# A change to a kernel

A Trainium2 kernel in raw Bass. Each change is traced through the code before it is run; then its result is given, and at the end why.

## The kernel

This version passes the check below. Parts that the changes do not touch are left out, as marked.

~~~python
from contextlib import ExitStack
import itertools
import math
import concourse.bass as bass
from concourse import mybir
F32 = mybir.dt.float32
F16 = mybir.dt.float16
BF16 = mybir.dt.bfloat16
I32 = mybir.dt.int32
U32 = mybir.dt.uint32
ALU = mybir.AluOpType
ACT = mybir.ActivationFunctionType
AX = mybir.AxisListType.X
N = 3125
NE = 100000
D = 256
R = 4
L = 4
TN = 125
T = N // TN
GD = 5
GPT = TN // GD
W = TN * R
# ... lines 24 to 26 left out
FIVE = 5
# ... lines 28 to 40 stand in the diff
MAGIC = 12582912.0
BATCH = 4
GB = 4
XHS = 4
RT = 4
N_ZX = 23
# ... lines 47 to 66 stand in the diff
rroot xn xh_hi xh_lo xh_iota xh rxt xnt lg sm2 rexp sel rpos posd pos_made fc cnt_mm bi_made ti_made b2
xbt_mm xbt up gl hh hl dn ybv idx y_last v_own out prep gld eg tab w cp""".split()
# ... lines 69 to 78 left out
    def did(self, instruction):
        instruction.then_inc(self.sem, 1)
        self.n += 1
    def then(self):
        self.e.wait_ge(self.sem, self.n)
# ... lines 84 to 92 left out
def batch(b):
    return range(RT * b, min(RT * b + RT, T))
class Near:
# ... lines 96 to 109 left out
        self.first = [sum(self.groups[:g]) for g in range(self.G + 1)]
        self.nodes = [between(TN * t, TN, 128 * i - HEAD, 128 * i + 128) for t, i in self.of_tile]
        self.part = [between(GD * g, GD, 128 * j - HEAD, 128 * j + 128) if j else (0, GD) for g, j in self.slots]
# ... lines 113 to 128 left out
        self.table = [[[0.0] * self.NK for _ in range(128)] for _ in range(NV)]
        self.heads = []
# ... lines 131 to 149 left out
        return sum(1 for i in range(b + 1) if self.maker(i) == self.maker(b))
# ... lines 151 to 170 left out
    def steps(self):
        TD, T_ = self.TD, T
        order = self.order = []
        self.done, self.place, self.pair_of, self.pair_after = [], {}, {}, {}
# ... lines 175 to 192 left out
        def run(engine, cost, at=0.0):
            time[engine] = max(time[engine], time["pe"], at) + cost
            return time[engine]
# ... lines 196 to 207 left out
        def follow(what, l, n):
# ... lines 209 to 275 left out
            elif what == "wsplit":
# ... lines 277 to 284 stand in the diff
                counted[n] = run("act", 0.6) + 0.2
# ... lines 286 to 296 left out
        def load_inverse(t):
            before = t - 1 if t not in (0, TD) else None
            if t in inverse and t not in loaded and (before is None or (0, before) in kind_last):
                order.append(("inv", 0, t))
# ... lines 301 to 307 stand in the diff
            return (before[1] >= 0 and before not in went
                    or what == "ra5" and n >= 3 and ("ra6", n - 3) not in went
                    or what == "ra5" and n >= XHS and went.get(("rs", n - XHS), 1e9) + 6.0 > time["pe"])
        def route(what, n):
# ... lines 312 to 442 left out
        for l in range(L):
# ... lines 444 to 454 left out
            def pick(margin):
# ... lines 456 to 461 left out
                if (q < self.NCH and rows.get(q, 1e9) + 6 * slack <= now and made.get((l, q // 5), 1e9) + slack <= now
                        and (far_pair is not None or free(l, "far") + 6 * slack <= now) and (l or tallied > q)):
                    t, first = self.of_tile[q]
# ... lines 465 to 477 left out
                if l == 0 and s < self.P and hot[s] + slack <= now and one[s // 4] + slack <= now:
                    g, j = self.slots[s]
                    t = g // GPT
                    if (t < 2 or dense >= T_ * (t - 1)) and (j or unit_at() <= now):
# ... lines 482 to 489 left out
                        if s == self.first[g + 1]:
                            follow("block", 0, g)
                            if g % GPT == GPT - 1:
                                built[t] = unit_ready["block", g] + 0.1
# ... lines 494 to 499 stand in the diff
                    if t == TD or (counted.get(t - 1, 1e9) <= now and (
# ... lines 501 to 575 left out
class Memory:
    def __init__(self, nc, ctx, c):
        def sb(name, shape, dt):
            return ctx.enter_context(nc.sbuf_tensor(f"n_{name}", shape, dt))
        def dram(name, shape, dt):
            return nc.dram_tensor(f"n_{name}", shape, dt).ap()
# ... lines 582 to 592 stand in the diff
        raf = self.raf = BIG[:, 0:50 * W].bitcast(F32)
        free = BIG[:, 50 * W:FR1]
        self.xps = tuple(BIG[:, FR1 + i * 2 * T * D:FR1 + (i + 1) * 2 * T * D].rearrange(
            "p (a c) -> p a c", a=2) for i in (1, 0))
        xpf = self.xpf = BIG[:, FR1:FR1 + 4 * T * D].bitcast(F32)
# ... lines 598 to 602 left out
        self.X = sb("X", [128, T, D], F32)
# ... lines 604 to 623 left out
        tabs = sb("tabs", [128, 4224], F32)
# ... lines 625 to 637 left out
        self.VS = tabs[:, 0:2 * c.PT * 128]
# ... lines 639 to 653 stand in the diff
        self.SF = raf[0:TN, 2400:3200]
# ... lines 655 to 670 left out
        self.off = small[:, 288:288 + c.NK].bitcast(I32)
        self.rows = sb("rows", [128, 2], I32)
# ... lines 673 to 679 left out
        self.nt = sb("nt", [128, 4, T], F32)
        self.ni = sb("ni", [128, 2, T], I32)
        self.sc = sb("sc", [128, 6, 4], F32)
        self.mv0 = sb("mv0", [128, T, 2], F32)
# ... lines 684 to 686 left out
        self.scale = self.si[:, 1, :].bitcast(F32)
# ... lines 688 to 690 left out
        self.WRS = sb("WRS", [128, 2, E8], F32)
# ... lines 692 to 698 stand in the diff
        self.mvr = route[:, 208:216].rearrange("p (j w) -> p j w", w=2)
# ... lines 700 to 706 stand in the diff
        self.SEL = sb("SEL", [128, 2, E8], BF16)
# ... lines 708 to 717 left out
        self.FSC = sb("FSC", [128, 2, E8], F32)
        self.bc = sb("bc", [128, 5, E8], F32)
        self.bt = xpf[0:1, 2 * NB * E8:2 * NB * E8 + 4 * NB].rearrange("p (k b) -> p k b", k=4)
        self.b8 = xpf[0:1, 0:NB * E8].rearrange("p (b e) -> p b e", e=E8)
        self.bi = xpf[0:1, NB * E8:2 * NB * E8].rearrange("p (b e) -> p b e", e=E8)
# ... lines 723 to 728 stand in the diff
        self.YB = raf[:, 4096:4096 + YS * D].rearrange("p (b d) -> p b d", b=YS)
        self.idh = sb("idh", [128, 128], F16)
    def bank(self, b, a=0, n=512, p=128):
        return self.PS[0:p, 512 * b + a:512 * b + a + n]
# ... lines 733 to 738 stand in the diff
        return (a["W1"][j].rearrange("(k p) h -> p k h", p=128) if j < E8
                else a["W2"][j - E8].rearrange("(m p) o -> p m o", p=128))
def edge_rows(d):
    return d.rearrange("(p e) -> p e", e=NE // TN)
def prep_sync(e, a, c, m, s):
    for p, n in ROWS:
        e.dma_start(m.DST[p:n], edge_rows(a["dst"])[p:n]).then_inc(s["dst"], 16)
    for p, n in ROWS:
        e.dma_start(m.ETY[p:n], edge_rows(a["etype"])[p:n]).then_inc(s["ety"], 16)
# ... lines 748 to 752 left out
    e.dma_start(m.EV[2 * NE:2 * NE + 2 * PADE].rearrange("(p e) -> p e", p=128),
                m.PAD.rearrange("p e w -> p (e w)")).then_inc(s["ev"], 16)
def prep_scalar(e, a, c, m, s):
    for p, n in ROWS:
        e.dma_start(m.SRC[p:n], edge_rows(a["src"])[p:n]).then_inc(s["src"], 16)
    for p, n in ROWS:
        e.dma_start(m.X[p:n, :, :], a["x"].rearrange("(k p) d -> p k d", p=TN)[p:n]).then_inc(s["x_in"], 16)
    for w, d in enumerate((a["lng"], a["lnb"])):
        e.dma_start(m.GAB[:, w, :, :].rearrange("p l d -> p (l d)"),
                    d.rearrange("l d -> (l d)").partition_broadcast(128)).then_inc(s["consts"], 16)
# ... lines 763 to 772 stand in the diff
    k.did(e.memset(m.rest, 0.0))
    k.did(e.memset(m.XT[:, :, :, :], 0.0))
# ... lines 775 to 781 stand in the diff
        k.did(e.memset(os[:, :, 126:128], 0.0))
    k.did(e.iota(m.EOF[:, :], [[CAP, E8]], base=0, channel_multiplier=0, allow_small_or_imprecise_dtypes=True))
# ... lines 784 to 790 left out
    k.did(e.affine_select(out=m.ident[:, :], in_=m.ident[:, :], compare_op=ALU.not_equal, fill=1.0, base=0,
                          pattern=[[-1, 128]], channel_multiplier=1))
    k.did(e.affine_select(out=m.idh[:, :], in_=m.idh[:, :], compare_op=ALU.not_equal, fill=1.0, base=0,
                          pattern=[[-1, 128]], channel_multiplier=1))
    k.did(e.affine_select(out=m.PRE[:, :], in_=m.ALL1[:, :], compare_op=ALU.is_gt, fill=0.0, base=0,
                          pattern=[[1, 128]], channel_multiplier=-1))
# ... lines 797 to 808 left out
        ins = e.matmul(m.PS[:, at:at + n], m.ONF, m.HM[:, at:at + n], start=True, stop=True)
# ... lines 810 to 813 left out
def rsqrt(e, q, m, var, out, times=1.0, plus=EPS):
    p, n = var.shape
    v, mh, t = (m.nt[0:p, i, 0:n] for i in range(3))
    q.did(e.tensor_scalar(v, var, times, plus, ALU.mult, ALU.add))
    q.did(e.tensor_scalar(mh, var, -0.5 * times, -0.5 * plus, ALU.mult, ALU.add))
    q.then()
    q.did(e.tensor_single_scalar(m.ni[0:p, 0, 0:n], v.bitcast(I32), 1, ALU.logical_shift_right))
    q.then()
    q.did(e.tensor_scalar(m.ni[0:p, 1, 0:n], m.ni[0:p, 0, 0:n], -1.0, float(0x5F3759DF), ALU.mult, ALU.add))
    y = m.ni[0:p, 1, 0:n].bitcast(F32)
    for i in range(3):
        q.then()
        if n == 1:
            q.did(e.scalar_tensor_tensor(t, y, mh, y, ALU.mult, ALU.mult))
        else:
            q.did(e.tensor_tensor(t, y, y, ALU.mult))
            q.then()
            q.did(e.tensor_tensor(t, t, mh, ALU.mult))
        q.then()
        new = out if i == 2 else m.nt[0:p, 3, 0:n]
        q.did(e.scalar_tensor_tensor(new, t, 1.5, y, ALU.add, ALU.mult))
        y = new
def prep_vector(e, q, a, c, m, s, flag):
# ... lines 837 to 857 left out
    e.scalar_tensor_tensor(m.EVS[:, :, 0], m.DST, 100.0, m.KF, ALU.mult, ALU.add).then_inc(s["keys"], 1)
# ... lines 859 to 868 left out
    e.tensor_tensor(m.off[:, :], m.cn[:, 2, :], m.tb[:, 1, :], ALU.add).then_inc(s["off"], 1)
    e.wait_ge(s["x_in"], 32)
    for t in range(T):
        q.did(e.bn_stats(m.bs0[0:TN, t, :], m.X[0:TN, t, :]))
# ... lines 873 to 889 stand in the diff
    q.then()
    tests(e, q, c, m, s)
    e.wait_ge(s["flag_pe"], 1)
    e.tensor_scalar(flag, m.bank(0, 0, 1, 1), 0.5, None, ALU.is_lt).then_inc(s["flag"], 1)
# ... lines 894 to 913 left out
    e.tensor_reduce(m.fl[:, 0:1], m.bd[:, :, :].rearrange("p a b -> p (a b)"), AX, ALU.add).then_inc(s["bad"], 1)
def scales_near(e, q, m, s):
# ... lines 916 to 928 left out
    q.did(e.tensor_scalar(m.si[:, 1, :], m.si[:, 0, :], -1.0, float(268 << 23), ALU.mult, ALU.add))
    q.did(e.tensor_scalar(m.si[:, 2, :], m.si[:, 0, :], float(-(14 << 23)), None, ALU.add))
# ... lines 931 to 937 stand in the diff
    e.wait_ge(s["rows_near"], 16 * c.PT)
    e.wait_ge(s["rows_far"], 16 * c.NG)
# ... lines 940 to 955 left out
def inverse_in(e, c, m, s, l, n):
    if l == 0:
        t, k = n, int(n >= c.TD)
        e.wait_ge(s["ind"], 32 * c.inv_count[t])
        before = t - c.TD * k
# ... lines 961 to 969 left out
def inverse_there(e, c, s, l, f):
# ... lines 971 to 974 left out
    else:
# ... lines 976 to 986 stand in the diff
# ... lines 987 to 989 left out
# ... lines 990 to 995 stand in the diff
                e.wait_ge(s["ind"], 32 * (c.inv_count[i] - 1))
            for p, n in ROWS:
# ... lines 998 to 1000 left out
        elif what == "load":
            lt, t = i // (5 * TD), c.tile_of(i // (5 * TD), i // 5 % TD)
            group = c.groups_of(lt, i // 5 % TD)[i % 5]
            before = c.load_after[i]
# ... lines 1005 to 1051 left out
        elif what == "zx":
            row = ZROWS * ZN * i
            n = min(ZN, (DUMMY + 128 - row) // ZROWS)
# ... lines 1055 to 1061 stand in the diff
            e.wait_ge(s["wst"], 3 * T)
# ... lines 1063 to 1070 left out
    e.wait_ge(s["ti_made"], 1)
    for i in range(XHS):
        e.wait_ge(s[f"scat{i}"], 32 * len(range(i, T, XHS)))
    for b in range(NB):
        if b >= 4:
            e.wait_ge(s["xbt_mm"], b - 3)
            e.wait_ge(s["idx"], b - 3)
        if b == 2:
            e.dma_start(m.W2HL[:, 8192:10240], m.WHL[12]).then_inc(s["whl2"], 16)
# ... lines 1080 to 1096 stand in the diff
    TD = c.TD
    e.wait_ge(s["gp_tr"], 1)
    for i in range(0, 2 * c.PT, 4):
        n = 128 * min(4, 2 * c.PT - i)
        e.wait_ge(s["gp_tr"], i // 4 + 1)
# ... lines 1102 to 1108 stand in the diff
            for p in range(n):
                ins = e.activation(os[:, p, 0:TN], m.io[:, 0:TN], ACT.Abs, bias=c.node(m, 4 * i + p), scale=-1.0)
# ... lines 1111 to 1119 left out
        elif what == "block":
# ... lines 1121 to 1126 left out
            rows = m.RA[:, at:at + 5, :].rearrange("p a b -> p (a b)").rearrange("p (k q) -> p k q", q=W)
# ... lines 1128 to 1145 left out
        elif what == "wsplit":
# ... lines 1147 to 1149 left out
            e.activation(m.WH[:, l % 2, 0].rearrange("p h r o -> p (h r o)"), m.WS[l][0], ACT.Copy,
                         scale=m.ws[:, l:l + 1]).then_inc(s["whi"], 1)
# ... lines 1152 to 1199 left out
def experts_scalar(e, a, c, m, s):
    e.wait_ge(s["ti_made"], 1)
    regs = [[[e.alloc_register(f"bs_{w}_{g}_{i}") for i in range(GB)] for g in range(2)] for w in range(2)]
    def expert(b, w):
        return e.snap(regs[w][b // GB % 2][b % GB], min_val=0, max_val=(E8 - 1) * (1, 4)[w])
# ... lines 1205 to 1210 left out
    for b in range(NB):
# ... lines 1212 to 1217 left out
        if b >= 2:
            e.wait_ge(s["hl"], b - 1)
        scale, bias = expert(b, 0), expert(b, 1)
        for k in range(4):
            ins = e.activation(m.H[:, b % 2, 128 * k:128 * k + 128], m.bank(b % 3, 128 * k, 128), ACT.Gelu,
                               bias=m.B1T[:, bass.ds(bias + k, 1)], scale=m.FSC[:, 0, bass.ds(scale, 1)])
        ins.then_inc(s["gl"], 1)
        e.wait_ge(s["gl"], b + 1)
        if b >= 3:
# ... lines 1227 to 1236 stand in the diff
    for what, l, i in c.order:
# ... lines 1238 to 1244 stand in the diff
                e.wait_ge(s["chunk"], g - GS + 1)
            e.indirect_dma_start(m.GR[:, g % GS, :], None, m.XD[l % 2][:, :],
                                 bass.IndirectOffsetOnAxis(ap=m.SIDX[:, i:i + 1], axis=0)
                                 ).then_inc(s[f"row{g % GS}"], 16)
        elif what == "ra7":
            if i == T - 1:
                e.wait_ge(s["a_free"], 20 * TD)
                e.iota(m.bi, [[1, NB], [0, E8]], base=0, channel_multiplier=0, allow_small_or_imprecise_dtypes=True
# ... lines 1253 to 1258 stand in the diff
                e.wait_ge(s["zx_out"], 16 * N_ZERO)
# ... lines 1260 to 1269 stand in the diff
    q.did(e.bn_aggr(m.mv[0:TN, 2 * k:2 * k + 2], m.bst[0:TN, k, :]))
    q.then()
    e.tensor_scalar(m.ve[0:TN, k:k + 1], m.mv[0:TN, 2 * k + 1:2 * k + 2], EPS, None, ALU.add).then_inc(ready, 1)
def far_prep(e, q, c, m, s):
    rel, mod = (m.GP[:, c.PT:c.NK, 0:128, w] for w in range(2))
    fc, src = m.FQ[:, 0], m.FQ[:, 1]
# ... lines 1276 to 1288 left out
    e.tensor_copy(m.SIDX[:, :], m.bank(3, 0, c.NCH)).then_inc(s["sx"], 1)
# ... lines 1290 to 1300 stand in the diff
    q.did(e.tensor_reduce(m.mxw[:, 16:17], m.B1T[:, :], AX, ALU.max, apply_absolute_value=True))
    e.wait_ge(s["pool_const"], N_CONST)
    e.wait_ge(s["vs"], math.ceil(c.PT / 2))
# ... lines 1304 to 1309 stand in the diff
            at = c.columns_of(i)
            e.tensor_scalar(m.OC[i % S][:, at], m.io[:, at], m.VS[:, i:i + 1], None, ALU.is_equal).then_inc(s["oc"], 1)
        elif what == "os" and c.maker(i) == "v":
            n = min(4, c.P - 4 * i)
            slots_free(e, s, i)
            src = m.VS[:, c.PT * 128 + 4 * i:c.PT * 128 + 4 * i + n]
            e.tensor_tensor(m.OS[i % 3][:, 0:n, 0:TN], m.io[:, 0:TN].unsqueeze(1).broadcast_to([128, n, TN]),
                            src.unsqueeze(2).broadcast_to([128, n, TN]), ALU.is_equal).then_inc(s["os_v"], 1)
# ... lines 1318 to 1335 left out
        elif what == "fl":
            hi, lo = (m.SH[i % 2 if l else 0][:, part, :, :, 0:TN] for part in range(2))
# ... lines 1338 to 1366 left out
        elif what == "low":
            t = c.done[i][1]
            hi, lo = m.halves(l + 1, t)
# ... lines 1370 to 1380 left out
        elif what == "split":
            n = 512 if i < E8 else 256
            src = m.stg[i % 2].rearrange("p (k h) -> p k h", h=n)
            hi, lo = (m.HL.rearrange("p (k a h) -> p k a h", a=2, h=n)[:, :, b, :] for b in range(2))
            e.wait_ge(s["split_hi"], i + 1)
            e.scalar_tensor_tensor(lo, src, m.fsc[:, i:i + 1], hi, ALU.mult, ALU.subtract).then_inc(s["split_lo"], 1)
        elif what in ("ra", "rr", "ra5", "ra6"):
            route_norms(e, q, c, m, s, what, i)
        elif what == "rc":
            choices(e, q, m, s, i)
# ... lines 1391 to 1404 stand in the diff
    inverse_there(e, c, s, l, f)
    if kind == "dense":
        e.wait_ge(s["a_free"], c.dense_groups(f))
    else:
        e.wait_ge(s["chunk"], c.chunks_done(l, c.done[f][1]))
# ... lines 1410 to 1412 left out
        ins = e.tensor_tensor(m.ST[:, h], m.bank(2 * p + h, 0, W).rearrange("p (n r) -> p r n", r=R),
                              m.INVB[:, k, :].rearrange("p (n r) -> p r n", r=R), ALU.mult)
# ... lines 1415 to 1443 left out
def route_norms(e, q, c, m, s, what, n):
# ... lines 1445 to 1454 left out
        e.tensor_tensor(x, x, m.XO[0:TN, n % 2, :], ALU.add).then_inc(s["x1"], 1)
# ... lines 1456 to 1467 left out
    else:
        e.wait_ge(s["xh_hi"], n + 1)
# ... lines 1470 to 1476 stand in the diff
        return a.unsqueeze(1).broadcast_to([TN, k, E8])
    logits, top, one, two = (m.L8[0:TN, i, 0:k, :] for i in range(4))
    e.wait_ge(s["lg"], batch(b)[-1] + 1)
    if b == 0:
        e.wait_ge(s["fc"], 32)
# ... lines 1482 to 1499 left out
def places(e, q, m, s, b):
    k, tiles = len(batch(b)), slice(RT * b, RT * b + len(batch(b)))
    new, one, two, at = (m.L8[0:TN, i, 0:k, :] for i in (1, 2, 3, 4))
# ... lines 1503 to 1520 left out
    q.did(e.reciprocal(m.PW[0:TN, tiles, 0], m.sm[0:TN, 2, 0:k]))
# ... lines 1522 to 1527 stand in the diff
    todo = [(k, w) for w in range(2) for k in range(c.PT)]
# ... lines 1529 to 1531 left out
        ins.then_inc(s["gp_tr"], 1)
# ... lines 1533 to 1539 stand in the diff
            pair(e, c, m, s, i)
# ... lines 1541 to 1553 left out
            count(e, c, m, s, i)
# ... lines 1555 to 1561 stand in the diff
                    k = 2 * part + h
# ... lines 1563 to 1604 left out
    before = c.unit_before[name]
# ... lines 1606 to 1617 left out
        ins = e.matmul(m.bank(4 + c.unit_of["degree", t], r, 1, TN), counts, one, start=True, stop=True)
    ins.then_inc(s["deg_mm"], 1)
def count(e, c, m, s, q):
    t, first = c.of_tile[q]
# ... lines 1622 to 1626 left out
    ins = e.matmul(m.bank(7, at, c.width[q]), m.ON16[:, :], ow, start=(first == 0), stop=False, skip_group_check=True)
# ... lines 1628 to 1645 left out
def dense_step(e, c, m, s, l, j):
# ... lines 1647 to 1653 left out
        e.wait_ge(s[f"slot{c.slot_of(n)}"], 16 * c.load_count[n])
# ... lines 1655 to 1661 stand in the diff
                           m.RA[0:TN, c.slot_of(n), W * (kk % 5):W * (kk % 5) + W],
                           start=(kk == 0 and part == 0), stop=(kk == T - 1 and part == 1))
    if kk % 5 == 4:
        ins.then_inc(s["a_free"], 1)
def chunk(e, c, m, s, l, q):
    g = c.NCH * l + q
    t, first = c.of_tile[q]
# ... lines 1669 to 1675 left out
        for part in range(2):
# ... lines 1677 to 1735 left out
        e.tensor_tensor(m.X[0:TN, t, :], m.X[0:TN, t, :], m.XO[0:TN, n % 2, :], ALU.add).then_inc(s["x1"], 1)
# ... lines 1737 to 1789 left out
def blocks_vector(e, q, c, m, s, ring):
# ... lines 1791 to 1796 stand in the diff
    q.did(e.tensor_scalar(bq[:, 0, :], bq[:, 0, :], MAGIC, -MAGIC, ALU.add, ALU.add))
# ... lines 1798 to 1801 left out
    e.wait_ge(s["bi_made"], 1)
# ... lines 1803 to 1808 left out
    q.did(e.tensor_reduce(bt[:, 1, :], m.b8, AX, ALU.add))
# ... lines 1810 to 1815 stand in the diff
# ... lines 1816 to 1824 left out
    e.sem_inc(s["ti_made"], 1)
    regs = [[[e.alloc_register(f"bv{c.TD}_{w}_{g}_{i}") for i in range(GB)] for g in range(2)] for w in range(2)]
    def expert(b, w):
        return e.snap(regs[w][b // GB % 2][b % GB], min_val=0, max_val=(E8 - 1) * (1, 256)[w])
    def down_evac(b):
        e.wait_ge(s["dn"], b + 1)
# ... lines 1831 to 1838 stand in the diff
            e.reg_load(wide[b // GB % 2], ti[0:1, 1, b:b + GB])
        if b >= W1S:
            e.wait_ge(s["up"], b - W1S + 1)
        at = e.snap(wide[b // GB % 2][b % GB], min_val=0, max_val=(E8 - 1) * 2048)
        e.tensor_copy(m.W1R[:, b % W1S, :], m.W1HL[:, bass.ds(at, 2048)]).then_inc(s["w1_put"], 1)
# ... lines 1844 to 1847 left out
    for b in range(NB + 2):
        if b < NB:
            if ring and b + W1S - 2 < NB:
                w1_copy(b + W1S - 2)
            if b % GB == 0:
                for w in range(2):
# ... lines 1854 to 1863 stand in the diff
            e.scalar_tensor_tensor(m.HHL[:, b % 3, 1, :], m.H[:, b % 2, :], m.fsc[:, bass.ds(expert(b, 0) + 24, 1)],
                                   m.HHL[:, b % 3, 0, :], ALU.mult, ALU.subtract).then_inc(s["hl"], 1)
        if b >= 2:
            down_evac(b - 2)
def experts(e, c, m, s, n_whl, ring):
    e.wait_ge(s["posd"], c.routes)
    e.matmul(m.bank(6, 280, E8, TN), m.ALL1[0:TN, 0:TN], m.SEL[0:TN, 1, :], start=True, stop=True
             ).then_inc(s["cnt_mm"], 1)
# ... lines 1872 to 1875 left out
    def expert(b):
        return e.snap(regs[b // GB % 2][b % GB], min_val=0, max_val=(E8 - 1) * 2048)
# ... lines 1878 to 1885 left out
    def up(b):
# ... lines 1887 to 1945 left out
        self.order = out
        self.done = []
        self.place = {}
# ... lines 1949 to 2069 left out
        for what in ("rb", "rc", "rd"):
# ... lines 2071 to 2076 left out
        return sum(1 for x in self.done[:f + 1] if x[2] == "dense") * 5
class DenseMemory:
    def __init__(self, nc, ctx, c):
        TD = c.TD
        def sb(name, shape, dt):
            return ctx.enter_context(nc.sbuf_tensor(f"{name}_{TD}", shape, dt))
        def dram(name, shape, dt):
            return nc.dram_tensor(f"s{TD}_{name}", shape, dt).ap()
# ... lines 2085 to 2089 left out
        self.XG = dram("xg", (DUMMY + 128, RW), F16)
        self.WHL = dram("whl", (2 * E8, 128, 2048), F16)
        self.YG = dram("yg", (1 + 2 * N, D), F32)
        self.y_rows = self.YG[1:, :]
        self.AD = dram("a", (TD, 128, T * W), F16)
        BIG = sb("BIG", [128, FR1 + 4 * T * D + 8 * R * D], F16)
# ... lines 2096 to 2098 left out
        self.xps = tuple(BIG[:, FR1 + i * 2 * T * D:FR1 + (i + 1) * 2 * T * D].rearrange(
            "p (a c) -> p a c", a=2) for i in (1, 0))
        xpf = self.xpf = BIG[:, FR1:FR1 + 4 * T * D].bitcast(F32)
# ... lines 2102 to 2104 left out
        self.X = sb("X", [128, T, D], F32)
# ... lines 2106 to 2109 left out
        self.tabs = sb("tabs", [128, 4224], I32)
# ... lines 2111 to 2150 left out
        self.gl = sb("gl", [112, 7], F32)
        self.bs0 = self.ST[:, :, :].rearrange("p a b -> p (a b)")[:, 0:6 * T].rearrange("p (t s) -> p t s", s=6)
        self.mv0 = sb("mv0", [128, T, 2], F32)
# ... lines 2154 to 2157 left out
        self.scale = self.si[:, 1, :].bitcast(F32)
# ... lines 2159 to 2177 left out
        self.XH = fx[:, 1530:3072].bitcast(F16).rearrange("p (b j d) -> p b j d", b=3, j=2)
        self.XB = fx[:, 3072:4100].bitcast(F16).rearrange("p (b d) -> p b d", b=4)
# ... lines 2180 to 2183 left out
        self.sm = sb("sm", [128, 6], F32)
        self.PW = sb("PW", [128, T, 2], F32)
# ... lines 2186 to 2191 left out
        self.ZX = raf[:, 10600:10857].bitcast(F16)
# ... lines 2193 to 2201 left out
        self.FSC = sb("FSC", [128, 2, E8], F32)
# ... lines 2203 to 2205 left out
        self.bt = xpf[0:1, 2 * NB * E8:2 * NB * E8 + 4 * NB].rearrange("p (k b) -> p k b", k=4)
        self.b8 = xpf[0:1, 0:NB * E8].rearrange("p (b e) -> p b e", e=E8)
        self.bi = xpf[0:1, NB * E8:2 * NB * E8].rearrange("p (b e) -> p b e", e=E8)
        self.ti = xpf[0:1, 5632:5632 + 5 * NB].bitcast(I32).rearrange("p (k b) -> p k b", b=NB)
        self.B2F = xpf[:, 0:2048]
        self.IDX = sb("IDX", [128, 4], I32)
# ... lines 2212 to 2214 left out
        self.YB = xpf[:, 5120:5632].rearrange("p (b d) -> p b d", b=2)
        self.idh = xpf[:, 5920:5984].bitcast(F16)
    def bank(self, b, a=0, n=512, p=128):
        return self.PS[0:p, 512 * b + a:512 * b + a + n]
    def two(self, t):
        at = (self.xpf if t < 16 else self.raf)[0:TN, 512 * (t % 16):512 * (t % 16) + 512]
        return at.rearrange("p (j d) -> p j d", j=2)
    def halves(self, l, t):
        return [self.xps[l % 2][0:TN, a, D * t:D * t + D] for a in range(2)]
    def expert(self, a, j):
        return (a["W1"][j].rearrange("(k p) h -> p k h", p=128) if j < E8
                else a["W2"][j - E8].rearrange("(m p) o -> p m o", p=128))
# ... lines 2227 to 2271 left out
    for what, l, i in c.order:
# ... lines 2273 to 2323 left out
        row = e.value_load(m.ti[0:1, 0, b:b + 1], min_val=0, max_val=DUMMY)
# ... lines 2325 to 2357 left out
        rows = m.RA[:, 5 * (t % 2):5 * (t % 2) + 5, :].rearrange("p a b -> p (a b)").rearrange(
            "p (k q) -> p k q", q=W)
# ... lines 2360 to 2364 left out
    for what, l, i in c.order:
# ... lines 2366 to 2421 left out
    def expert(b, w):
        return e.snap(regs[w][b // GB % 2][b % GB], min_val=0, max_val=(E8 - 1) * (1, 4)[w])
# ... lines 2424 to 2438 left out
        scale, bias = expert(b, 0), expert(b, 1)
# ... lines 2440 to 2469 left out
    k.did(e.affine_select(out=m.ident[:, :], in_=m.ident[:, :], compare_op=ALU.not_equal, fill=1.0, base=0,
                          pattern=[[-1, 128]], channel_multiplier=1))
    k.did(e.affine_select(out=m.PRE[:, :], in_=m.ALL1[:, :], compare_op=ALU.is_gt, fill=0.0, base=0,
                          pattern=[[1, 128]], channel_multiplier=-1))
# ... lines 2474 to 2488 left out
    for what, l, i in c.order:
# ... lines 2490 to 2492 left out
        elif what in ("ra2", "ra4"):
# ... lines 2494 to 2516 left out
    e.iota(m.bi, [[1, NB], [0, E8]], base=0, channel_multiplier=0, allow_small_or_imprecise_dtypes=True
           ).then_inc(s["bi_made"], 1)
# ... lines 2519 to 2907 left out
def kernel(**inputs):
# ... lines 2909 to 2914 left out
    for name, short in zip(_INS, _NAMES):
        v = _np.ascontiguousarray(inputs[name])
        arrays[f"in_{name}_dram"] = v
        args[short] = nc.dram_tensor(f"in_{name}_dram", v.shape, _mybir.dt.from_np(v.dtype),
# ... lines 2919 to 2921 left out
    args["table"] = nc.dram_tensor("slot_table", table.shape, F32, kind="ExternalInput").ap()
    args["out"] = nc.dram_tensor("out_0_dram", (N, D), F32, kind="ExternalOutput").ap()
# ... lines 2924 to 2926 left out
~~~

## The check

Each version is built for the chip and then run in the instruction-level simulator with its race detector on. The run must end, and the outputs must be finite and agree with the reference within bounds. A version can fail by a data race, a semaphore race, a deadlock, NaN or inf, wrong values, a read of memory that it has not written, or a refusal by the build. The simulator fills memory that was never written with NaN and refuses most reads of bytes that still belong to an earlier tile.

## Change 1, to the kernel above

~~~diff
--- before.py
+++ after.py
@@ -28,13 +28,14 @@
 S = 12
 E8 = 8
 LOADED = (3, 8, 13, 19)
-YS = 4
+YS = 3
 W1S = 4
 HID = 512
 CAP = 3200
 DUMMY = E8 * CAP
 NB = 56
 RW = 514
+RG = 516
 FR1 = 30 * W + 2048 * E8
 EPS = 1e-5
 NV = 9
@@ -47,20 +48,21 @@
 ZROWS = 96
 ZN = 5
 N_ZERO = math.ceil((DUMMY + 128) / ZROWS / ZN)
+ZERO_FROM, ZERO_STEP = 50, 4
 ROWS = (0, 112), (112, TN)
 HEAD = 32
 SIGMA = 4.0
 NH = NE // HEAD
 PADE = 4096
-PREP = """dst src ety heads hd keys ev table off rows_near rows_far rel bad flag_pe flag x_in consts scales ln
+PREP = """dst src ety heads hd keys ev table off rows_near rows_far rel bad flag_pe flag x_in consts scales norm ln
 hi0 xp xd0 pool_const v_own b1 fc""".split()
 NEARS = """vs gp_tr b1_tr b1t far_sub sc_tr sx oc os_a os_v ab pair block store0 store1 dk0 dk1 a_free deg_mm invb ind
 inv0 inv1 inv2 cnt cne chunk win_made fgb xd1 w0 w1 xt xtc sev wst wev z exp xnew hi lo
 shi slo wmax wput wsc whi wlo stage0 stage1 maxed mx_tr mxb mx_b fsc split_hi split_lo hl_out zx_out whl whl2
 xo0 xo1 x1 xn xh_hi xh_lo xh_iota xh rxt xnt lg sm2 rexp sel rpos posd pos_made
-cnt_mm bi_made ti_made b2 w1_put xbt_mm xbt up gl hh hl dn ybv idx y_last out""".split()
+cnt_mm bi_made ti_made b2 w1_put xbt_mm xbt up gl hh hl dn ybv idx gate out""".split()
 NEARS += [f"slot{i}" for i in range(6)] + [f"row{i}" for i in range(GS)] + [f"scat{i}" for i in range(XHS)]
-NEARS += [f"xb{i}" for i in range(4)] + [f"yb{i}" for i in range(YS)] + [f"g{i}" for i in range(len(LOADED) + 1)]
+NEARS += [f"xb{i}" for i in range(4)] + [f"yb{i}" for i in range(YS)]
 DENSES = """padded edges x_in consts pool_const ev r0 gathered gp_tr vs b1 b1_tr ln hi0 xp oc os slot_free evac
 store0 store1 w0 w1 a_free deg_sum deg_tot deg_mm deg sev xt xtc wst wev ve root mmin exp xnew hi lo
 stage0 stage1 maxed mx_tr mxb mx_b fsc split_hi split_lo hl_out zx_made zx_out whl2 whl xo0 xo1 x1 rve
@@ -277,8 +279,8 @@
                 split_in[l] = run("dve", 3.0, run("act", 2.6)) + 0.3
             elif what == "block":
                 unit_ready["block", n] = run("act", 0.6) + 0.2
-                if n < N_ZERO:
-                    order.append(("zx", 0, n))
+                if n >= ZERO_FROM and (n - ZERO_FROM) % ZERO_STEP == 0 and (n - ZERO_FROM) // ZERO_STEP < N_ZERO:
+                    order.append(("zx", 0, (n - ZERO_FROM) // ZERO_STEP))
             elif what == "tile":
                 job(time["pe"] + 5.0, "degree", 0, n)
             elif what == "counts":
@@ -301,7 +303,7 @@
                 loaded[t] = max(inverse[t], time["pe"]) + 4.0
         first_built = self.first[GPT]
         ROUTE = ("ra", "rr", "ra5", "ra6", "ra7", "rb", "rl", "rc", "rd", "rs")
-        COST = dict(ra=1.2, rr=2.5, ra5=1.0, ra6=0.5, rc=2.9, rd=2.4)
+        COST = dict(ra=1.2, rr=2.5, ra5=1.0, ra6=0.5, rc=2.9, rd=3.2)
         def held(what, n):
             before = {"ra": ("ra5", n - RT), "ra5": ("rb", n - 3), "rb": ("rl", n - 1), "rl": ("rc", n // RT - 1),
                       "rc": ("rd", n - 1)}.get(what, (what, -1))
@@ -494,6 +496,14 @@
                                 follow("tile", 0, t)
                         if s == first_built // 2:
                             later(time["pe"], "far", 0, 0)
+                        for k in range(5):
+                            if s == first_built * (1 + k) // 12:
+                                order.append(("high0", 0, k))
+                                run("act", 1.5)
+                            if s == first_built * (4 + k) // 10:
+                                order.append(("low0", 0, k))
+                                order.append(("xstore0", 0, k))
+                                run("dve", 1.6)
                         return True
                 if l == 0 and tallied < self.NCH and made.get((0, tallied // 5), 1e9) + slack <= now:
                     t, first = self.of_tile[tallied]
@@ -582,11 +592,9 @@
         self.EV = dram("ev", (2 * (NE + PADE),), F32)
         self.IND = dram("ind", (T, W), F32)
         self.XD = [dram(f"xd{i}", (N, 2 * D), F16) for i in range(2)]
-        self.XG = dram("xg", (DUMMY + 128, RW), F16)
+        self.XG = dram("xg", (DUMMY + 128, RG), F16)
         self.WHL = dram("whl", (2 * E8, 128, 2048), F16)
         self.MW = dram("mw", (L, 128), F32)
-        self.YG = dram("yg", (YS + 2 * N, D), F32)
-        self.y_rows = self.YG[YS:, :]
         self.AD = dram("a", (c.TD, 128, T * W), F16)
         BIG = sb("BIG", [128, FR1 + 4 * T * D + 8 * R * D], F16)
         self.RA = BIG[:, 0:50 * W].rearrange("p (a b) -> p a b", b=5 * W)
@@ -639,15 +647,15 @@
         self.SCOL = tabs[:, 1792:1792 + c.NG * 128]
         self.CNT = self.INVB[0:1, 2, :]
         self.DK = tabs[0:T, 2176:2676].bitcast(F16).rearrange("p (b w) -> p b w", b=2)
-        self.ZX = tabs[32:32 + ZROWS, 2176:2176 + RW // 2].bitcast(F16)
+        self.ZX = tabs[32:32 + ZROWS, 2176:2176 + RG // 2].bitcast(F16)
         self.OS = [tabs[:, 2676 + 256 * i:2932 + 256 * i].bitcast(BF16).rearrange("p (s w) -> p s w", s=4)
                    for i in range(2)] + [self.FG[:, :].bitcast(BF16).rearrange("p (s w) -> p s w", s=4)]
         self.XO = self.RL[:, 0, :, :]
         self.XN = [d[:, 0, :] for d in (self.BI, self.GA, self.BE)]
         self.XNT = wl[:, 1792:2042].rearrange("p (h n) -> p h n", h=2)
-        self.XH = [x[:, 514 * i:514 * i + 514].bitcast(F16).rearrange("p (j d) -> p j d", j=2)
+        self.XH = [x[:, RG * i:RG * i + RG].bitcast(F16).rearrange("p (j d) -> p j d", j=2)
                    for x, i in ((tabs, 0), (tabs, 1), (tabs, 2), (W2HL[:, 4 * 2048:].bitcast(F32), 0))]
-        self.XB = tabs[:, 3072:4100].bitcast(F16).rearrange("p (b d) -> p b d", b=4)
+        self.XB = tabs[:, 3072:3072 + 2 * RG].bitcast(F16).rearrange("p (b d) -> p b d", b=4)
         self.DST = raf[0:TN, 0:800].bitcast(I32)
         self.SRC = raf[0:TN, 800:1600].bitcast(I32)
         self.ETY = raf[0:TN, 1600:2400].bitcast(I32)
@@ -692,7 +700,7 @@
         self.BRS = sb("BRS", [128, E8], F32)
         self.INVA = sb("INVA", [128, T, R], F32)
         self.PW = self.INVA[:, :, 0:2]
-        route = tabs[:, 1542:1792]
+        route = tabs[:, 1548:1792]
         self.L8 = route[:, 0:160].rearrange("p (k j e) -> p k j e", k=5, e=E8)
         self.SELB = route[:, 160:176].bitcast(BF16).rearrange("p (j e) -> p j e", e=E8)
         self.I8 = route[:, 176:208].bitcast(U32).rearrange("p (j e) -> p j e", e=E8)
@@ -700,7 +708,7 @@
         self.rsr = route[:, 216:220]
         self.PF = route[:, 220:228].rearrange("p (j w) -> p j w", w=2)
         self.two8 = route[:, 228:236].rearrange("p (j w) -> p j w", w=2)
-        self.sm = route[:, 236:248].rearrange("p (k j) -> p k j", k=3)
+        self.sm = sb("sm", [128, 12], F32)[:, :].rearrange("p (k j) -> p k j", k=3)
         self.POS = self.INVA[:, :, 2:4].bitcast(I32)
         self.PRE = sb("PRE", [128, 128], BF16)
         self.ALL1 = sb("ALL1", [128, 128], BF16)
@@ -723,6 +731,9 @@
         self.ti = xpf[0:1, 5632:5632 + 5 * NB].bitcast(I32).rearrange("p (k b) -> p k b", b=NB)
         self.B2F = xpf[:, 0:2048]
         self.IDX = sb("IDX", [128, 4], I32)
+        self.GT = sb("GT", [128, 4], F32)
+        self.KW = xpf[0:1, 1120:1120 + 5 * NB].rearrange("p (k b) -> p k b", k=5)
+        self.TW = xpf[0:1, 6200:6200 + 2 * NB].bitcast(I32).rearrange("p (k b) -> p k b", k=2)
         self.XBT = xpf[:, 2048:2560].bitcast(F16).rearrange("p (b n) -> p b n", b=2)
         self.H = xpf[:, 2560:3584].rearrange("p (b n) -> p b n", b=2)
         self.HHL = xpf[:, 3584:5120].bitcast(F16).rearrange("p (b a n) -> p b a n", b=3, a=2)
@@ -733,6 +744,8 @@
     def two(self, t):
         at = (self.xpf if t < 16 else self.raf)[0:TN, 512 * (t % 16):512 * (t % 16) + 512]
         return at.rearrange("p (j d) -> p j d", j=2)
+    def fifth(self, l, k):
+        return [self.xps[l % 2][0:TN, a, 5 * D * k:5 * D * k + 5 * D] for a in range(2)]
     def halves(self, l, t):
         return [self.xps[l % 2][0:TN, a, D * t:D * t + D] for a in range(2)]
     def expert(self, a, j):
@@ -763,10 +776,10 @@
     e.dma_start(m.b1s, a["b1"].rearrange("e (m p) -> (e m) p", p=128)).then_inc(s["b1"], 16)
     e.dma_start(m.WRS[:, :, :], a["Wr"].rearrange("(k p) e -> p k e", p=128)).then_inc(s["fc"], 16)
     e.dma_start(m.BRS[:, :], a["br"].partition_broadcast(128)).then_inc(s["fc"], 16)
-    e.wait_ge(s["scales"], 1)
+    e.wait_ge(s["norm"], 1)
     for t in range(T):
-        e.wait_ge(s["ln"], t + 1)
-        e.activation(m.halves(0, t)[0], m.X[0:TN, t, :], ACT.Copy, scale=m.scale[0:TN, 0:1]).then_inc(s["hi0"], 1)
+        e.activation(m.X[0:TN, t, :], m.X[0:TN, t, :], ACT.Identity, bias=m.nt[0:TN, 0, t:t + 1],
+                     scale=m.nt[0:TN, 3, t:t + 1]).then_inc(s["ln"], 1)
 N_CONST = 22
 def prep_gpsimd(e, c, m, s):
     k = Own(e, s["pool_const"])
@@ -775,7 +788,7 @@
     k.then()
     k.did(e.iota(m.io[:, :], [[1, W]], base=0, channel_multiplier=0, allow_small_or_imprecise_dtypes=True))
     k.did(e.memset(m.onef[:, :], 1.0))
-    k.did(e.iota(m.rows[:, :], [[1, 2]], base=YS, channel_multiplier=2))
+    k.did(e.iota(m.rows[:, :], [[0, 2]], base=N, channel_multiplier=-1))
     k.did(e.memset(m.mh[:, :], -0.5))
     for os in m.OS:
         k.did(e.memset(os[:, :, 125:126], 1.0))
@@ -873,17 +886,17 @@
     q.then()
     for t in range(T):
         q.did(e.bn_aggr(m.mv0[0:TN, t, :], m.bs0[0:TN, t, :]))
+    q.then()
+    rsqrt(e, q, m, m.mv0[0:TN, :, 1], m.nt[0:TN, 3, :])
+    q.then()
+    e.scalar_tensor_tensor(m.nt[0:TN, 0, :], m.mv0[0:TN, :, 0], -1.0, m.nt[0:TN, 3, :], ALU.mult, ALU.mult
+                           ).then_inc(s["norm"], 1)
     scales_near(e, q, m, s)
-    rsqrt(e, q, m, m.mv0[0:TN, :, 1], m.nt[0:TN, 3, :])
-    q.then()
     e.wait_ge(s["rows_near"], 16 * c.PT)
     for i in range(c.PT):
         q.did(e.tensor_scalar(m.GP[:, i, 0:129, 0], m.GP[:, i, 0:129, 0], m.tb[:, 2, i:i + 1], None, ALU.subtract))
     q.then()
     e.sem_inc(s["rel"], 1)
-    for t in range(T):
-        e.tensor_scalar(m.X[0:TN, t, :], m.X[0:TN, t, :], m.mv0[0:TN, t, 0:1], m.nt[0:TN, 3, t:t + 1],
-                        ALU.subtract, ALU.mult).then_inc(s["ln"], 1)
     e.wait_ge(s["rows_far"], 16 * c.NG)
     for i in range(c.PT, c.NK):
         q.did(e.tensor_scalar(m.GP[:, i, 0:129, 0], m.GP[:, i, 0:129, 0], m.tb[:, 2, i:i + 1], None, ALU.subtract))
@@ -931,7 +944,7 @@
     q.then()
     e.sem_inc(s["scales"], 1)
 PREP_DONE = dict(dst=32, src=32, ety=32, heads=1, hd=1, keys=3, ev=48, table=16, off=1, rel=1, bad=1, x_in=32,
-                 consts=32, b1=16, fc=32, scales=1, ln=T, hi0=T, pool_const=N_CONST)
+                 consts=32, b1=16, fc=32, scales=1, norm=1, ln=T, pool_const=N_CONST)
 def prep_over(e, c, s):
     for name, n in PREP_DONE.items():
         e.wait_ge(s[name], n)
@@ -976,11 +989,6 @@
         e.wait_ge(s[f"inv{f % 3}"], 16 * ((c.TD, T - c.TD, 0)[f % 3] + (f - T) // 3 + 1))
 def sync_program(e, a, c, m, s):
     TD = c.TD
-    for part in range(2):
-        e.wait_ge(s["xp"], T)
-        for p, n in ROWS:
-            e.dma_start(m.XD[0][:, D * part:D * part + D].rearrange("(t p) d -> p t d", p=TN)[p:n],
-                        m.xps[0][p:n, part, :].rearrange("p (t d) -> p t d", d=D)).then_inc(s["xd0"], 16)
     for what, l, i in c.order:
         if what == "tile":
             at = c.slot_of(5 * i)
@@ -990,6 +998,13 @@
             e.dma_start(m.DK[:, i % 2, :], m.RA[125:126, at:at + 5, :].rearrange("p a (k q) -> p (a k) q", q=W)
                         ).then_inc(s[f"dk{i % 2}"], 16)
             e.dma_start(m.AD[i], m.RA[:, at:at + 5, :].rearrange("p a b -> p (a b)")).then_inc(s[f"store{i % 2}"], 16)
+        elif what == "xstore0":
+            e.wait_ge(s["xp"], i + 1)
+            for part in range(2):
+                rows = m.XD[0][5 * TN * i:5 * TN * i + 5 * TN, D * part:D * part + D].rearrange("(t p) d -> p t d", p=TN)
+                for p, n in ROWS:
+                    e.dma_start(rows[p:n], m.xps[0][p:n, part, 5 * D * i:5 * D * i + 5 * D].rearrange(
+                        "p (t d) -> p t d", d=D)).then_inc(s["xd0"], 16)
         elif what == "ind":
             e.wait_ge(s["invb"], c.inv_count[i])
             if c.inv_count[i] > 1:
@@ -1055,7 +1070,12 @@
             if i == 0:
                 e.wait_ge(s["pool_const"], N_CONST)
             e.dma_start(m.XG[row:row + ZROWS * n, :].rearrange("(a p) d -> p a d", p=ZROWS),
-                        m.ZX.unsqueeze(1).broadcast_to([ZROWS, n, RW])).then_inc(s["zx_out"], 16)
+                        m.ZX.unsqueeze(1).broadcast_to([ZROWS, n, RG])).then_inc(s["zx_out"], 16)
+        elif what == "ra6":
+            t = c.done[3 * T + i][1]
+            e.wait_ge(s["x1"], i + 1)
+            for p, n in ROWS:
+                e.dma_start(a["out"][TN * t + p:TN * t + n, :], m.X[p:n, t, :]).then_inc(s["out"], 16)
         elif what == "whl":
             e.wait_ge(s["hl_out"], 16 * 16)
             e.wait_ge(s["a_free"], 15 * TD)
@@ -1080,17 +1100,13 @@
             e.dma_start(m.B2F, a["b2"].rearrange("e h -> (e h)").partition_broadcast(128)).then_inc(s["b2"], 16)
         row = e.value_load(m.ti[0:1, 0, b:b + 1], min_val=0, max_val=DUMMY)
         e.dma_start(m.XB[:, b % 4, :], m.XG[bass.ds(row, 128), :]).then_inc(s[f"xb{b % 4}"], 16)
-    wait_outputs_ready(e, s, YS)
-    for t in range(T):
-        for p, n in ROWS:
-            e.dma_start(m.two(t)[p:n].rearrange("p j d -> p (j d)"), gathered(m, t)[p:n]).then_inc(s[f"g{load_group(t)}"], 16)
     e.wait_ge(s["out"], 32 * T)
+    for i in range(YS):
+        e.wait_ge(s[f"yb{i}"], 16 * len(range(i, NB, YS)))
 def wait_outputs_ready(e, s, ys):
     e.wait_ge(s["dn"], NB)
     for i in range(ys):
         e.wait_ge(s[f"yb{i}"], 16 * (NB // ys))
-def load_group(t):
-    return sum(1 for first in LOADED if t >= first)
 def gathered(m, t):
     return m.y_rows.rearrange("(n j) d -> n (j d)", j=2)[TN * t:TN * t + TN]
 def scalar_program(e, a, c, m, s):
@@ -1102,7 +1118,12 @@
         e.activation(m.VS[:, 128 * i:128 * i + n], m.bank(4 + i // 4, 0, n), ACT.Copy).then_inc(s["vs"], 1)
     e.wait_ge(s["vs"], math.ceil(c.PT / 2))
     e.wait_ge(s["pool_const"], N_CONST)
+    e.wait_ge(s["scales"], 1)
+    e.wait_ge(s["ln"], T)
     for what, l, i in c.order:
+        if what == "high0":
+            e.activation(m.fifth(0, i)[0], m.X[0:TN, 5 * i:5 * i + 5, :], ACT.Copy, scale=m.scale[0:TN, 0:1]
+                         ).then_inc(s["hi0"], 1)
         if what == "os" and c.maker(i) == "a":
             n, os = min(4, c.P - 4 * i), m.OS[i % 3]
             slots_free(e, s, i)
@@ -1227,10 +1248,6 @@
             e.wait_ge(s["dn"], b - 2)
         e.activation(m.HHL[:, b % 3, 0, :], m.H[:, b % 2, :], ACT.Copy,
                      scale=m.fsc[:, bass.ds(expert(b, 0) + 24, 1)]).then_inc(s["hh"], 1)
-    for t in range(T):
-        e.wait_ge(s["y_last"], t + 1)
-        for p, n in ROWS:
-            e.dma_start(a["out"][TN * t + p:TN * t + n, :], m.X[p:n, t, :]).then_inc(s["out"], 16)
 def gpsimd_program(e, a, c, m, s):
     TD = c.TD
     e.wait_ge(s["vs"], math.ceil(c.PT / 2))
@@ -1238,7 +1255,7 @@
         if what == "gather":
             g = c.NCH * l + i
             if i == 0:
-                e.wait_ge(s[f"xd{l % 2}"], (64, 32 * T, 64 + 32 * T, 64 * T)[l])
+                e.wait_ge(s[f"xd{l % 2}"], (320, 32 * T, 320 + 32 * T, 64 * T)[l])
                 e.wait_ge(s["sx"], 2)
                 e.wait_ge(s["b1t"], 1)
             if g >= GS:
@@ -1253,6 +1270,7 @@
                        ).then_inc(s["bi_made"], 1)
         elif what == "rs":
             e.wait_ge(s["pos_made"], i // RT + 1)
+            e.wait_ge(s["gate"], i // RT + 1)
             e.wait_ge(s["xh_iota"], i + 1)
             e.wait_ge(s["xh"], i + 1)
             if i == 0:
@@ -1260,10 +1278,19 @@
             for j in range(2):
                 e.indirect_dma_start(m.XG[:, :], bass.IndirectOffsetOnAxis(ap=m.POS[0:TN, i, j:j + 1], axis=0),
                                      m.XH[i % XHS][0:TN, j, :], None).then_inc(s[f"scat{i % XHS}"], 16)
+    e.wait_ge(s["ti_made"], 1)
+    e.wait_ge(s["out"], 32 * T)
     for b in range(NB):
+        before = [e.value_load(m.TW[0:1, i - 1, b:b + 1], min_val=16, max_val=16 * ((b - i) // YS + 1))
+                  for i in range(1, YS) if i <= b]
         e.wait_ge(s["ybv"], b + 1)
-        e.indirect_dma_start(m.YG[:, :], bass.IndirectOffsetOnAxis(ap=m.IDX[:, b % 4:b % 4 + 1], axis=0),
-                             m.YB[:, b % YS, :], None).then_inc(s[f"yb{b % YS}"], 16)
+        if b >= YS:
+            e.wait_ge(s[f"yb{b % YS}"], 16 * (b // YS))
+        for i, done in enumerate(before):
+            e.wait_ge(s[f"yb{(b - 1 - i) % YS}"], done)
+        e.indirect_dma_start(a["out"][:, :], bass.IndirectOffsetOnAxis(ap=m.IDX[:, b % 4:b % 4 + 1], axis=0),
+                             m.YB[:, b % YS, :], None, bounds_check=N - 1, oob_is_err=False, compute_op=ALU.add
+                             ).then_inc(s[f"yb{b % YS}"], 16)
 def norm_stats(e, q, m, src, k, ready):
     q.did(e.bn_stats(m.bst[0:TN, k, :], src))
     q.then()
@@ -1290,11 +1317,6 @@
 def vector_program(e, done, a, c, m, s):
     TD = c.TD
     q = Own(e, s["v_own"], done)
-    for t in range(T):
-        hi, lo = m.halves(0, t)
-        e.wait_ge(s["hi0"], t + 1)
-        e.scalar_tensor_tensor(lo, m.X[0:TN, t, :], m.scale[0:TN, 0:1], hi, ALU.mult, ALU.subtract
-                               ).then_inc(s["xp"], 1)
     e.wait_ge(s["b1_tr"], 1)
     e.tensor_copy(m.B1T[:, :], m.bank(0, 0, 32)).then_inc(s["b1t"], 1)
     e.wait_ge(s["b1t"], 1)
@@ -1304,6 +1326,11 @@
     for what, l, i in c.order:
         if what == "far":
             far_prep(e, q, c, m, s)
+        elif what == "low0":
+            hi, lo = m.fifth(0, i)
+            e.wait_ge(s["hi0"], i + 1)
+            e.scalar_tensor_tensor(lo, m.X[0:TN, 5 * i:5 * i + 5, :], m.scale[0:TN, 0:1], hi, ALU.mult, ALU.subtract
+                                   ).then_inc(s["xp"], 1)
         elif what == "hot":
             if i >= S:
                 e.wait_ge(s["pair"], i - S + 1)
@@ -1391,14 +1418,6 @@
         elif what == "rd":
             places(e, q, m, s, i)
     blocks_vector(e, q, c, m, s, True)
-    for t in range(T):
-        e.wait_ge(s[f"g{load_group(t)}"], 32 * sum(1 for i in range(T) if load_group(i) == load_group(t)))
-        both, n = m.two(t), c.place[L - 1, t] - (L - 1) * T
-        q.did(e.scalar_tensor_tensor(m.X[0:TN, t, :], both[:, 0, :], m.PW[0:TN, n, 0:1], m.X[0:TN, t, :],
-                                     ALU.mult, ALU.add))
-        q.then()
-        e.scalar_tensor_tensor(m.X[0:TN, t, :], both[:, 1, :], m.PW[0:TN, n, 1:2], m.X[0:TN, t, :],
-                               ALU.mult, ALU.add).then_inc(s["y_last"], 1)
 def finish(e, c, m, s, l, f):
     kind, p = c.done[f][2], c.pair_of[f]
     k = int(kind == "far") if l == 0 else f % 3
@@ -1470,7 +1489,7 @@
         e.scalar_tensor_tensor(m.XH[n % XHS][0:TN, 0, D:2 * D], xn, m.fsc[0:TN, 16:17], m.XH[n % XHS][0:TN, 0, 0:D],
                                ALU.mult, ALU.subtract).then_inc(s["xh_lo"], 1)
         e.tensor_scalar(m.XH[n % XHS][0:TN, :, 2 * D:RW].bitcast(I32), m.rows[0:TN, :].unsqueeze(2),
-                        float(2 * TN * c.done[f][1]), None, ALU.add).then_inc(s["xh_iota"], 1)
+                        float(-TN * c.done[f][1]), None, ALU.add).then_inc(s["xh_iota"], 1)
 def choices(e, q, m, s, b):
     k = len(batch(b))
     def wide(a):
@@ -1522,6 +1541,10 @@
     q.then()
     q.did(e.tensor_tensor(m.PW[0:TN, tiles, 1], m.sm[0:TN, 1, 0:k], m.PW[0:TN, tiles, 0], ALU.mult))
     q.then()
+    e.wait_ge(s["xh_hi"], batch(b)[-1] + 1)
+    for i in batch(b):
+        ins = e.tensor_copy(m.XH[i % XHS][0:TN, :, RW:RG].bitcast(F32), m.PW[0:TN, i, :].unsqueeze(2))
+    ins.then_inc(s["gate"], 1)
 def tensor_program(e, a, c, m, s):
     e.wait_ge(s["pool_const"], N_CONST)
     e.wait_ge(s["rel"], 1)
@@ -1533,7 +1556,6 @@
     e.wait_ge(s["b1"], 16)
     e.transpose(m.bank(0, 0, 32), m.b1s, m.ident[0:32, 0:32]).then_inc(s["b1_tr"], 1)
     e.wait_ge(s["vs"], math.ceil(c.PT / 2))
-    e.wait_ge(s["ln"], T)
     e.wait_ge(s["b1t"], 1)
     for what, l, i in c.order:
         if what == "pair":
@@ -1555,7 +1577,7 @@
         elif what == "xt":
             t = c.done[i][1]
             e.wait_ge(s["sev"], i + 1)
-            e.wait_ge(s["lo"], c.place[l - 1, t] + 1) if l else e.wait_ge(s["xp"], t + 1)
+            e.wait_ge(s["lo"], c.place[l - 1, t] + 1) if l else e.wait_ge(s["xp"], t // 5 + 1)
             turned = m.bank(2 * c.pair_of[i], 0, 256).bitcast(F16)
             for part in range(2):
                 for h in range(2):
@@ -1655,7 +1677,7 @@
     if kk == 0:
         accumulator_free(e, c, s, l, p, out)
     if i == 0:
-        e.wait_ge(s["lo"], c.place[l - 1, k] + 1) if l else e.wait_ge(s["xp"], k + 1)
+        e.wait_ge(s["lo"], c.place[l - 1, k] + 1) if l else e.wait_ge(s["xp"], k // 5 + 1)
     for h in range(2):
         for part in range(2):
             ins = e.matmul(m.bank(2 * p + h, 0, W), m.xps[l % 2][0:TN, part, D * k + 128 * h:D * k + 128 * h + 128],
@@ -1791,6 +1813,14 @@
     bq, bt, ti, ys = m.bc[0:TN], m.bt, m.ti, YS if ring else 2
     def rows(k):
         return m.bc[0:1, k, :].unsqueeze(1).broadcast_to([1, NB, E8])
+    if ring:
+        e.wait_ge(s["bi_made"], 1)
+        for i in range(1, YS):
+            q.did(e.tensor_scalar(m.KW[:, i, :], m.bi[:, :, 0], 1.0 / YS, -(i + 1.0) / YS, ALU.mult, ALU.add))
+        q.then()
+        q.did(e.tensor_scalar(m.KW[:, 1:YS, :], m.KW[:, 1:YS, :], MAGIC, -MAGIC, ALU.add, ALU.add))
+        q.then()
+        q.did(e.tensor_scalar(m.KW[:, 1:YS, :], m.KW[:, 1:YS, :], 16.0, 16.0, ALU.mult, ALU.add))
     e.wait_ge(s["cnt_mm"], 1)
     q.did(e.tensor_scalar(bq[:, 0, :], m.bank(6, 280, E8, TN), 63.5, 1.0 / 128, ALU.add, ALU.mult))
     q.then()
@@ -1810,6 +1840,13 @@
     q.then()
     q.did(e.tensor_tensor(bt[:, 2, :], m.bi[:, :, 0], bt[:, 1, :], ALU.subtract))
     q.then()
+    if ring:
+        for i in range(1, YS):
+            q.did(e.tensor_scalar(m.KW[:, YS + i - 1, :], bt[:, 2, :], float(i), None, ALU.is_lt))
+        q.then()
+        q.did(e.tensor_tensor(m.KW[:, YS:, :], m.KW[:, YS:, :], m.KW[:, 1:YS, :], ALU.mult))
+        q.then()
+        q.did(e.tensor_scalar(m.TW[:, :, :], m.KW[:, YS:, :], 16.0, None, ALU.max))
     q.did(e.tensor_scalar(bt[:, 2, :], bt[:, 2, :], 128.0, None, ALU.mult))
     q.then()
     q.did(e.scalar_tensor_tensor(bt[:, 2, :], bt[:, 0, :], float(CAP), bt[:, 2, :], ALU.mult, ALU.add))
@@ -1831,8 +1868,13 @@
         e.wait_ge(s["b2"], 16) if b == 0 else None
         if b >= ys:
             e.wait_ge(s[f"yb{b % ys}"], 16 * (b // ys))
-        e.scalar_tensor_tensor(m.YB[:, b % ys, :], m.bank(3 + b % 3, 0, D), m.FSC[:, 1, bass.ds(expert(b, 0), 1)],
-                               m.B2F[:, bass.ds(expert(b, 1), D)], ALU.mult, ALU.add).then_inc(s["ybv"], 1)
+        row = e.scalar_tensor_tensor(m.YB[:, b % ys, :], m.bank(3 + b % 3, 0, D), m.FSC[:, 1, bass.ds(expert(b, 0), 1)],
+                                     m.B2F[:, bass.ds(expert(b, 1), D)], ALU.mult, ALU.add)
+        if ring:
+            q.did(row)
+            q.then()
+            row = e.tensor_scalar(m.YB[:, b % ys, :], m.YB[:, b % ys, :], m.GT[:, b % 4:b % 4 + 1], None, ALU.mult)
+        row.then_inc(s["ybv"], 1)
     wide = [[e.alloc_register(f"bw{c.TD}_{g}_{i}") for i in range(GB)] for g in range(2)] if ring else []
     def w1_copy(b):
         if b % GB == 0:
@@ -1854,10 +1896,12 @@
                     e.reg_load(regs[w][b // GB % 2], ti[0:1, (2, 4)[w], b:b + GB])
             e.wait_ge(s[f"xb{b % 4}"], 16 * (b // 4 + 1))
             if b >= 4:
-                e.wait_ge(s[f"yb{b % ys}"], 16 * ((b - 4) // ys + 1))
+                e.wait_ge(s[f"yb{(b - 4) % ys}"], 16 * ((b - 4) // ys + 1))
             rows_of = m.XB[:, b % 4, 2 * D:RW].bitcast(I32)
             if ring:
-                e.tensor_scalar(m.IDX[:, b % 4:b % 4 + 1], rows_of, float(b % YS), None, ALU.max).then_inc(s["idx"], 1)
+                q.did(e.tensor_copy(m.GT[:, b % 4:b % 4 + 1], m.XB[:, b % 4, RW:RG].bitcast(F32)))
+                e.tensor_scalar(m.IDX[:, b % 4:b % 4 + 1], rows_of, -1.0, float(N), ALU.mult, ALU.add
+                                ).then_inc(s["idx"], 1)
             else:
                 e.tensor_copy(m.IDX[:, b % 4:b % 4 + 1], rows_of).then_inc(s["idx"], 1)
             e.wait_ge(s["hh"], b + 1)
~~~

### Trace

1. Hunks in order.
   - Constants: `YS` 4→3, `RG = 516`, zeroing steps moved, semaphores `norm` and `gate` added, `y_last` and `g*` dropped.
   - `steps()`: new `zx` placement, and `high0`/`low0`/`xstore0` for k = 0..4.
   - `Memory`: `XG`, `ZX`, `XH`, `XB` widened; `route` from 1548; `sm`, `GT` new tensors; `KW`, `TW` in `xpf`; `YG` gone; `fifth` added.
   - Prep: normalisation moves to ScalarE, `rows` counts down from `N`.
   - Sync: `XD[0]` stores by fifths, `out` stores at `ra6`, final gather removed.
   - GpSimd: gather limit 320, `gate` wait, accumulating scatter to `out`.
   - Vector: `low0`, gate copy, `KW`/`TW`, gated `YB`, new `IDX` formula. Final combine removed.
   - Tensor: `xp` counts become `t // 5 + 1`.

2. Layout. Three `XH` slots in `tabs` end at 3·516 = 1548, where `route` now starts. Its last kept view ends at 236 of 244 columns, and `sm` has left it. One slot is 516 words = 1032 halves = 2·516. `XB` has 1032 words = 2064 halves = 4·516, ending at 4104 of 4224. The gate word begins at half 514, byte 1028, a multiple of 4. `ZX` covers 2176:2434 on partitions 32..127, while `DK` is on partitions 0..24. Lines 604 to 623 and 625 to 637, including `m.rest`, are left out; the printed ranges of `XH`, `route` and `XB` do not collide with one another. New SBUF is 48 + 16 bytes per partition.

3. Does normalisation race? The vector queue finishes `bn_stats`, then `bn_aggr`, then `rsqrt`, with `q.then()` before `nt[...,0,:]` is overwritten by -mean·rstd, and increments `norm`. ScalarE waits `norm` 1 and rewrites X in place. x·rstd - mean·rstd equals the old formula. `high0` follows waits for `scales` 1 and `ln` T, and `low0` waits `hi0` i+1. Each X reader on the path is ordered.

4. `XD[0]` stores: five fifths × two parts × two row ranges × 16 = 320, matching `(320, 32 * T, 320 + 32 * T, 64 * T)`. Tile 0 waits `xp` 1, tile 12 waits 3, tile 24 waits 5. Fifth 2 holds tiles 10..14. These close.

5. Could the order deadlock? High k is placed at (1+k)/12 of `first_built`, low k at (4+k)/10, so high precedes low. The last low is at 0.8, before the first tile is complete, so `low0` precedes dense work on that tile. `far` is issued no earlier than half. A chunk on PE before low 4 would need all 320 counts and might block later pairs. Its gather, far preparation and `free(l, "far")` come first; the pick lines are partly left out. No printed line shows a chunk that early, so this remains a risk, not a finding.

6. Operand shapes: `m.fifth(0,i)[0]` is [125, 1280], while `X[0:TN, 5*i:5*i+5, :]` is [125, 5, 256]. Both name 1280 elements per partition, in the same contiguous order. The Trainium skill describes an operand as a start address plus step and count pairs, so each side has its own pattern. Whether the builder compares shapes is not printed.

7. Zeroing: `N_ZERO` = ceil(25728/480) = 54. Steps fall at blocks 50, 54, …, 262, all below 300. The `zx_out` wait of 16·54 before the first scatter is met.

8. Row tags: the iota gives N-p, then -125t, so the tag is N-token, from 3125 down to 1. `IDX` = N - tag = token. An empty row has tag 0 and so index 3125, above `bounds_check=N - 1`, and is dropped. Its gate is 0 too. No token is lost.

9. Gate copy: route i uses `XH[i % 4]`, and a batch of four has four distinct slots. The vector waits `xh_hi` for the batch's last tile. The scheduler holds `ra5` n until `rs` n-4 has gone, and `rd` comes after `ra5`/`ra6`, so this wait has a producer placed earlier. `PW` is complete by `q.then()`, and the scatter waits `gate` i//4+1. Closed by that wait.

10. `KW` is xpf 1120:1400, just after `bt` (896:1120). `TW` is 6200:6312, inside the old `xps[1]` (0:6400) and clear of `ti` (5632:5912), `B2F` (0:2048) and `HHL` (to 5120). The first write waits `bi_made`, itself after `a_free` 20·TD. The vector queue has by then consumed every tile's layer-3 result, so the transposes of that data are finished. `B2F` overwrites `KW` only after its use, since its DMA follows `ti_made`.

11. `KW` arithmetic: round((b-i-1)/3) is floor((b-i)/3). For b=5, i=1: round(1) = 1, and 32 is waited. For b=55, i=2: round(52/3 = 17.33) = 17, giving 288; block 53 is the 18th on its slot, 18·16 = 288. For same-expert predecessors the product is 0 and the maximum gives 16, inside `value_load` bounds.

12. Can two accumulates meet on one row? The Trainium skill warns that another write landing between an accumulate's read and write is lost. Within an expert the tokens differ. Block b waits b-1 or b-2 when `bt[:,2] < i`, that is, when they belong to another expert, and always waits b-3. Block b-1 has already waited b-4, and so on back. Initial rows are ordered by `out` 32·T before block 0.

13. Rings: the vector waits `yb{b%3}` 16·(b//3) before `YB` reuse. `IDX` b waits scatter b-4 through `(b - 4) % ys`; b=4 waits yb0 at 16, b=55 waits yb0 at 16·18 for block 51. That scatter needs `down_evac(51)`, done in iteration 53, so no cycle. For the dense path with ys=2, (b-4)%2 = b%2. `GT` slot b is read in iteration b+2, after `q.then()`, and rewritten in b+4.

14. Output stores: `ra6` waits `x1` i+1 with the matching `c.done[3T+i]` tile. Final yb counts are 19, 19, 18. The sum is X plus gate times expert output, as before.

15. Weighing: the riskiest new access is the accumulating scatter into `out`. It is closed by the `TW` waits, the slot wait and `out` 32·T. Left open are the early chunk order and the builder's view of the unequal shapes. No printed line fails, so the forecast is a pass.

Verdict before the run: it passes the check (chance of passing: 72 in 100).

### Result

The version produced NaN or inf.

~~~text
NonfiniteError: n_tabs has 8 nan elements, 0.012403100775193798%
~~~

## Trying a fix

The message names `n_tabs`, 8 NaN and 0.012403100775193798%: 8 divided by that share is 64500 elements, which is 125 × 516. That is one `rs` scatter source, `m.XH[i % XHS][0:TN, j, :]`, checked as F16. The change puts fp32 `PW` bits into halves `RW:RG`. A gate's upper half is a finite F16 pattern, but its arbitrary lower 16 bits can have all five exponent bits set. The old tag, a small integer, could not. A repair must carry the gate in two finite halves. A high F16 value and an F16 residual fit the same two columns. The `XG` to `XB` load carries the same bits, so mending the writer covers it, and the `GT` reader must add the two.

~~~diff
--- before.py
+++ after.py
@@ -1544,5 +1544,9 @@
     e.wait_ge(s["xh_hi"], batch(b)[-1] + 1)
     for i in batch(b):
-        ins = e.tensor_copy(m.XH[i % XHS][0:TN, :, RW:RG].bitcast(F32), m.PW[0:TN, i, :].unsqueeze(2))
+        q.did(e.tensor_copy(m.XH[i % XHS][0:TN, :, RW:RW + 1], m.PW[0:TN, i, :].unsqueeze(2)))
+    q.then()
+    for i in batch(b):
+        ins = e.tensor_tensor(m.XH[i % XHS][0:TN, :, RW + 1:RG], m.PW[0:TN, i, :].unsqueeze(2),
+                              m.XH[i % XHS][0:TN, :, RW:RW + 1], ALU.subtract)
     ins.then_inc(s["gate"], 1)
 def tensor_program(e, a, c, m, s):
@@ -1900,5 +1904,6 @@
             rows_of = m.XB[:, b % 4, 2 * D:RW].bitcast(I32)
             if ring:
-                q.did(e.tensor_copy(m.GT[:, b % 4:b % 4 + 1], m.XB[:, b % 4, RW:RG].bitcast(F32)))
+                q.did(e.tensor_tensor(m.GT[:, b % 4:b % 4 + 1], m.XB[:, b % 4, RW:RW + 1],
+                                      m.XB[:, b % 4, RW + 1:RG], ALU.add))
                 e.tensor_scalar(m.IDX[:, b % 4:b % 4 + 1], rows_of, -1.0, float(N), ALU.mult, ALU.add
                                 ).then_inc(s["idx"], 1)
~~~

Gates lie between 0 and 1, so both the rounded half and its residual are finite F16 values, and their sum keeps about 22 bits. Zero rows still give gate 0. The residual reads the high half after `q.then()`, and `gate` is raised by the last residual write, after all the others on that queue. No space is added. The remaining risk is what the NaN stop hid: the accumulating scatter into `out`, its bounds check and the register waits, none of which had run yet. Chance of passing: 76 in 100.

The patched version passed the check.

The run confirms that no scatter or load now trips the check, and that the accumulating scatter, its bounds check and its register waits pass too; the patched version was not run on a chip. The patch takes the offending bit patterns out of the buffer itself. It meets the simulator's test; a chip would likely not have needed it. "A repair must carry the gate in two finite halves" is too strong: a DMA declared in an integer dtype on both sides might pass too, which was not run. It gives up the exact fp32 gate and adds one `q.then()` per batch. "keeps about 22 bits" is too much for small gates, whose F16 residual is subnormal. That gates lie between 0 and 1 rests partly on left-out lines.

## Why change 1 failed

The deciding rule is that the simulator tests a DMA's elements in the dtype that the DMA declares. It is read from the message's element count and from the repair; the message does not state it. Before the change only F16 values and small int32 tags crossed in these rows, and both halves of such a tag are finite.

The fp32 gates themselves were finite. A chip would likely have been unharmed: source and destination were both F16, and the Trainium skill's DMA page makes the default operation a memcpy, with a cast only where dtypes differ. Not run.

The trace in hindsight. Step 9 stopped short. It took up the "Gate copy", tested slots, `xh_hi` and `q.then()`, and closed on ordering: "Closed by that wait." Step 2 had checked only that the gate word starts at "byte 1028, a multiple of 4". Both assumed that fp32 bits may travel in a buffer of another dtype, and no step asked in which dtype the scatter and the `XB` load see them. The printed `.bitcast(F16)` on `XH`, `dram("xg", (DUMMY + 128, RG), F16)` and the uncast scatter source show it.

The row tag beside it offered the comparison. In the passing kernel an int32 tag also crossed as F16, but its values reach at most 6253, below 0x7C00 = 31744, with a zero upper half. The new tag is at most 3125. A gate's low half has no such bound.

Step 15 named the accumulating scatter as riskiest, which the patched version passes, and left the fp32 payload out; its "No printed line fails" was false, since the uncast scatter source is printed. The counts in steps 4, 7, 11 and 13 stand on recounting.

To carry over. When a change packs bits of another dtype into a floating-point buffer that a DMA moves, check that no element, read in the dtype the DMA declares, has all its exponent bits set (the bits of 0x7C00 in F16), as well as slots and waits. Small non-negative integers pass where an arbitrary mantissa need not.
